# A change to a kernel

A Trainium2 kernel in raw Bass. Each change is traced through the code before it is run; then its result is given, and at the end why.

## The inputs

From the reference program:

~~~python
kernel_name = 'mk_conv_preact_d2_conv_nhwc384_r2_4deea0'
~~~

The reference program's inputs, by name, type and shape:

~~~text
x: float32 [16, 56, 56, 192]
L0_conv_W_attn: float32 [192, 54]
L0_conv_b_attn: float32 [54]
L0_conv_W_v: float32 [192, 192]
L0_conv_b_v: float32 [192]
L0_conv_W_proj: float32 [192, 192]
L0_conv_b_proj: float32 [192]
L1_conv_qkv_weight: float32 [576, 192]
L1_conv_qkv_bias: float32 [576]
L1_conv_proj_weight: float32 [192, 192]
L1_conv_proj_bias: float32 [192]
L1_conv_rel_pos_bias_table: float32 [169, 12]
~~~

## The kernel

This version passes the check below. Parts that the changes do not touch are left out, as marked.

~~~python
from contextlib import ExitStack
import numpy as np
import concourse.bass as bass
from concourse import mybir
F32 = mybir.dt.float32
BF16 = mybir.dt.bfloat16
ALU = mybir.AluOpType
ACT = mybir.ActivationFunctionType
AX = mybir.AxisListType
B, H, W, C = 16, 56, 56, 192
HALF = C // 2
EPS = 1e-5
GROUP = C // 32
NP = B // 2
T = 3
LO, HI = slice(0, 64), slice(64, 128)
ORDER = (0, 2, 1)
# ... lines 18 to 25 left out
CHUNKS = H // ROWS
LAST = CHUNKS - 1
CT = ROWS * W
TT = 112
NT = CT // TT
# ... lines 31 to 42 left out
WS, SHIFT = 7, 3
NH, HD = 12, 16
NW = W // WS
N = WS * WS
RT = NW * N
PAIRS = NW // 2
SLOT = 64
HP = NH // 2
NTAB = 2 * WS - 1
XP = W + SHIFT
STEPS = 2 * PAIRS
AHEAD = 2
SOFTS = 2 * AHEAD
TURNS = NW * PAIRS
QUERIES = SLOT + N
EDGE = 3 * N + SLOT
ONE = 16
R0, R1, R2 = 4, 5, 6
# ... lines 61 to 66 stand in the diff
    ctx = ExitStack()
    with ctx:
        def sb(name, shape, dt=F32):
            return ctx.enter_context(nc.sbuf_tensor(name, shape, dt))
        def sem(name):
            return ctx.enter_context(nc.semaphore(name))
        ident = sb("ident", [128, 128])
        identb = sb("identb", [128, 128], BF16)
        gm = sb("gm", [128, 7, 128])
        sel = sb("sel", [QK * SPLITS, KK, 128], BF16)
        wa_s = sb("wa_s", [128, T, 64])
        wv_s = sb("wv_s", [128, T, C])
        wp_s = sb("wp_s", [128, T, C])
        wt = sb("wt", [128, T, 3 * C])
        wot = sb("wot", [128, T, C])
        mid = sb("mid", [128, 4, 128])
        relb = sb("relb", [128, 4, NH * N])
        ba_s = sb("ba_s", [128, 1])
        bias = sb("bias", [128, 6, T])
        qb = sb("qb", [128, T])
        kb = sb("kb", [128, T, 2])
        me = sb("me", [128, 2])
        bout = sb("bout", [128, T])
        eps_s = sb("eps_s", [128, 1])
        table_t = sb("table_t", [128, 1])
# ... lines 92 to 97 stand in the diff
        mu0 = sb("mu0", [128, T])
        gd = sb("gd", [128, T, 2])
        gsq = sb("gsq", [128, T])
        gstd = sb("gstd", [128, T])
        ga = sb("ga", [128, T])
        gb = sb("gb", [128, T])
        mx = sb("mx", [128, SOFTS, NH])
        sm = sb("sm", [128, SOFTS, NH])
        rc = sb("rc", [128, SOFTS, NH])
        vbd1 = sb("vbd1", [2 * N, NW, 2, C])
        ot = sb("ot", [TT, NT, 2 * C])
# ... lines 109 to 125 left out
        vbd0, xw = plan(s_base, ("vbd0", [2 * N, NW, 2, C], F32), ("xw", [128, 2, T, RT], F32))
# ... lines 127 to 134 left out
        xin, sp_, pt, yt, fin, xr = plan(
# ... lines 136 to 139 left out
        P = ctx.enter_context(nc.psum_tensor("P", [128, 8, 512], F32))
# ... lines 141 to 143 left out
        zeroed = sem("zeroed"); rel_zero = sem("rel_zero"); zeroed_ba = sem("zeroed_ba"); idents = sem("idents"); w_cast = sem("w_cast")
# ... lines 145 to 147 left out
        x_turned = sem("x_turned"); x_kept = sem("x_kept"); x_stat = sem("x_stat")
# ... lines 149 to 160 left out
        xw_first = sem("xw_first"); xw_ok = sem("xw_ok"); xr_ok = sem("xr_ok"); vs_zero = sem("vs_zero"); stage_due = sem("stage_due")
        q_mm = sem("q_mm"); q_kept = sem("q_kept"); k_mm = sem("k_mm"); k_kept = sem("k_kept")
# ... lines 163 to 165 left out
        p_turned = sem("p_turned"); p_kept = sem("p_kept"); y_mm = sem("y_mm"); y_kept = sem("y_kept")
        out_mm = sem("out_mm"); fin_ok = sem("fin_ok"); fin_wrap = sem("fin_wrap"); ot_mm = sem("ot_mm"); ot_kept = sem("ot_kept")
        out_in = [sem(f"out_in{t}") for t in range(NT)]
# ... lines 169 to 180 left out
        def pair_after(w, p, n):
            return divmod(PAIRS * w + p + n, PAIRS)
        NW_IN, NLIN, NGM, NSEL, NBIAS = 4, 12, 10, 6, 26
        col = lambda v: v.rearrange("(p a) -> p a", a=1)
        @block.sync
        def _(sp):
# ... lines 187 to 216 left out
            sp.wait_ge(zeroed, 2)
# ... lines 218 to 231 left out
            sp.wait_ge(zeroed, 3)
# ... lines 233 to 238 left out
            with sp.Fori(0, NP) as i:
# ... lines 240 to 252 left out
                def store(w, t):
                    R = NW * i + w
                    sp.wait_ge(ot_kept, ONE + NT * R + t + 1)
# ... lines 256 to 284 left out
        def _(pe):
# ... lines 286 to 332 left out
            def values_wide(bank):
                first, second = wide((bank, bank + 2), wv_s, 0, xn, CT)
                first.then_inc(v_mm, 1)
                second.then_inc(v_mm, 1)
# ... lines 337 to 341 left out
            def values_outer(j, bank):
                col = 64 if j else 0
# ... lines 344 to 365 left out
            for c in range(CHUNKS):
                pe.wait_ge(x_in[c % 2], ONE + 32 * (c // 2 + 1))
                for j in range(T):
                    pe.wait_ge(x_kept, ONE + T * (c - 1) + j + 1)
# ... lines 370 to 385 left out
            pe.wait_ge(x_kept, ONE + T * CHUNKS)
# ... lines 387 to 393 left out
            middle(5, wot, 0, 2, bias[:, 4, :].unsqueeze(2), 1).then_inc(bout_mm, 1)
# ... lines 395 to 398 left out
            with pe.Fori(0, NP) as i:
                G0 = CHUNKS * i
                def reps(c, n):
# ... lines 402 to 407 left out
                    for b, (k, j) in enumerate(OPS[n]):
                        col = (c % 2) * T * CT + j * CT
# ... lines 410 to 422 left out
                def project_outer(j):
                    col = 64 if j else 0
# ... lines 425 to 435 left out
                def prepare(c, n):
                    G = G0 + c
                    if n < 2:
                        if c == 0 and n == 0:
                            pe.wait_ge(ot_kept, ONE + NT * NW * i)
# ... lines 441 to 533 left out
                def first_keys(banks, n):
                    a, b, src = P[:, banks[0], 0:n], P[:, banks[1], 0:n], xw[:, 0, :, 0:n]
                    pe.wait_ge(xw_first, ONE + 2 * i + 1)
                    mm(a, wt[LO, 1, C:C + 128], src[LO, 1], start=True, stop=False)
                    mm(b, wt[HI, 1, C + 64:C + 192], src[HI, 1], start=True, stop=False)
                    pe.wait_ge(xw_zero, ONE + i + 1)
                    mm(a, wt[:, 0, C:C + 128], src[:, 0], start=False, stop=True).then_inc(kh_mm, 1)
                    pe.wait_ge(xw_first, ONE + 2 * i + 2)
                    mm(b, wt[:, 2, C + 64:C + 192], src[:, 2], start=False, stop=True).then_inc(kh_mm, 1)
                    middle(2, wt, C, 1, src, n).then_inc(kh_mm, 1)
                def first_queries(banks, bank, n):
                    src = xw[:, 0, :, 0:n]
                    first, second = wide(banks, wt, 0, src, n)
# ... lines 547 to 578 stand in the diff
                    third.then_inc(out_mm, 1)
                def window_values(w, h):
                    src, v = xw[:, w % 2, :, :], slice(2 * C, 3 * C)
                    tok = lambda p: slice((2 * h + p) * 2 * N, (2 * h + p + 1) * 2 * N)
                    out_of = lambda bank, p: P[0:2 * N, bank, p * C:(p + 1) * C]
                    for p in range(2):
                        mm(out_of(R0, p), src[LO, 1, tok(p)], wt[LO, 1, v], start=(p == 0), stop=False)
                        mm(out_of(R1, p), src[HI, 1, tok(p)], wt[HI, 1, v], start=(p == 0), stop=False)
                    for bank, j in ((R0, 0), (R1, 2)):
                        for p in range(2):
                            last = mm(out_of(bank, p), src[:, j, tok(p)], wt[:, j, v], start=False, stop=(p == 1))
                        last.then_inc(vv_mm, 1)
                def scores(w, p):
# ... lines 592 to 597 left out
                    elif p == (2 if w == 0 else 0):
                        pe.wait_ge(q_kept, ONE + T * (NW * i + w + 1))
                        pe.wait_ge(k_kept, ONE + T * (NW * i + w + 1))
                    for n in range(T):
                        for half in range(2):
                            for r in range(4):
                                j = COLUMN[r // 2][n]
                                rows = slice(32 * r, 32 * r + 32)
# ... lines 606 to 610 left out
                def turn_probs(w, p):
                    D = TURNS * i + PAIRS * w + p
                    pe.wait_ge(t_add, ONE + min(2 * (PAIRS * w + p + AHEAD), 2 * TURNS) + 2 * TURNS * i)
# ... lines 614 to 621 left out
                def attend(w, p):
# ... lines 623 to 627 left out
                    pe.wait_ge(y_kept, ONE + D)
                    for n in range(T):
                        for e in range(2):
                            for half in range(2):
                                for r in range(4):
# ... lines 633 to 637 left out
                                    col = j * 2 * N + half * N
# ... lines 639 to 647 left out
                def turn_next(w, j, bank):
                    c = w - 1
                    if j == 0:
                        pe.wait_ge(x_in[c % 2], ONE + 32 * ((4 - c % 2) * (i + 1) + c // 2 + 1))
# ... lines 652 to 658 stand in the diff
                            begin_keys(1)
                            end_keys(1)
                        elif p == 2:
# ... lines 662 to 695 stand in the diff
                    if w == 0:
                        if p == 0:
                            pe.wait_ge(vs_kept, ONE + 4 * (R + 1))
                            pe.wait_ge(xw_ok, ONE + T * ((NW - 1) * i + 1))
                            begin_queries(1)
                            end_queries(1)
                        elif p == 1:
                            pe.wait_ge(k_kept, ONE + T * (R + 2))
                            window_values(1, 0)
                        elif p == 3:
                            pe.wait_ge(vs_kept, ONE + 4 * (R + 2))
# ... lines 707 to 723 stand in the diff
                        pe.wait_ge(ot_kept, ONE + NT * (R - 1) + 1)
                        pe.wait_ge(xw_ok, ONE + T * ((NW - 1) * i + w + 2))
                        begin_queries(w + 2)
                    else:
                        pe.wait_ge(ot_kept, ONE + NT * (R - 1) + 1)
                        turn_out(w - 1, 1, R2)
                        pe.wait_ge(vs_kept, ONE + 4 * (R + 2))
                        turn_out(w - 1, 2, R0)
                        turn_out(w - 1, 3, R1)
                def between_last(p):
                    w, Gn = NW - 1, CHUNKS * (i + 1)
                    R = NW * i + w
                    x_count = ONE + T * (CHUNKS * (i + 1) + w - 1)
                    if p == 0:
                        pe.wait_ge(y_kept, ONE + PAIRS * R)
                        turn_next(w, 0, Y_BANK)
                        pe.wait_ge(ot_kept, ONE + NT * (R - 2) + 3)
                        turn_next(w, 1, R0)
                        pe.wait_ge(ot_kept, ONE + NT * (R - 2) + 4)
                        turn_next(w, 2, R1)
                        pe.wait_ge(x_kept, x_count + 1)
                    elif p == 1:
                        end_out(w - 1)
                        pe.wait_ge(fin_ok, ONE + T * (R - 1) + 1)
# ... lines 748 to 751 left out
                    else:
                        pe.wait_ge(ot_kept, ONE + NT * (R - 1) + 2)
                        turn_out(w - 1, 2, R1)
                        turn_out(w - 1, 3, R2)
                def after_last(p):
                    w, Gn = NW - 1, CHUNKS * (i + 1)
                    R = NW * i + w
                    x_count = ONE + T * (CHUNKS * (i + 1) + w - 1)
                    if p == 0:
                        pe.wait_ge(ot_kept, ONE + NT * (R - 1))
                        pe.wait_ge(x_kept, x_count + 3)
                        begin_out(w - 1)
                    elif p == 1:
                        group_variances(2 * i + 2, R0)
                    elif p == 2:
                        turn_out(w - 1, 0, R1)
                        turn_out(w - 1, 1, R2)
                        turn_logits(Gn, NEXT_BANK)
                def window_row(w):
                    for p in range(PAIRS):
                        turn_probs(w, p)
                        if w < NW - 1:
                            between(w, p)
                        else:
                            between_last(p)
# ... lines 777 to 782 stand in the diff
                        else:
                            after_last(p)
                first_keys((0, 1), EDGE)
                first_queries((R0, R1), R2, EDGE)
                pe.wait_ge(vs_zero, ONE + 3 * i + 3)
                scores(0, 0)
                window_values(0, 0)
                scores(0, 1)
# ... lines 791 to 797 stand in the diff
                window_values(0, 1)
                for w in range(NW):
                    window_row(w)
# ... lines 801 to 805 left out
                pe.wait_ge(ot_kept, ONE + NT * R)
                begin_out(w, (R1, R2), Y_BANK)
                end_out(w, (R1, R2), Y_BANK)
# ... lines 809 to 814 left out
                pe.wait_ge(ot_kept, ONE + NT * R + 1)
                turn_out(w, 3, R1)
        @block.scalar
        def _(act):
# ... lines 819 to 825 left out
            def keep_x(image, c, j, bank):
                act.wait_ge(x_turned, ONE + T * (CHUNKS * image + c) + j + 1)
                go(xa[:, j, c * ROWS:(c + 1) * ROWS, 0:W],
                   P[:, bank, 0:CT].rearrange("p (r n) -> p r n", n=W), ACT.Copy).then_inc(x_kept, 1)
# ... lines 830 to 867 left out
            act.wait_ge(zeroed, 4)
# ... lines 869 to 887 left out
            with act.Fori(0, NP) as i:
# ... lines 889 to 929 left out
                go(xw[:, 0, 0, :].rearrange("p (w r c) -> p w r c", r=WS, c=WS),
                   xa[:, 0, SHIFT:SHIFT + WS, SHIFT:XP].rearrange("p r (w c) -> p w r c", c=WS), ACT.Identity,
                   bias=gb[:, 0:1], scale=ga[:, 0:1]).then_inc(xw_zero, 1)
                def keep_first_queries(n, bank):
                    j = ORDER[n]
                    act.wait_ge(qh_mm, ONE + T * i + n + 1)
                    go(qs[:, 0, j, 0:EDGE], P[:, bank, 0:EDGE], ACT.Identity, bias=qb[:, j:j + 1]).then_inc(qh_kept, 1)
                def keep_first_keys(n, bank):
                    j = ORDER[n]
                    act.wait_ge(kh_mm, ONE + T * i + n + 1)
                    go(kbd[:, 0, j, 0, 0:EDGE], P[:, bank, 0:EDGE], ACT.Identity, bias=kb[:, j, 0:1], scale=me[:, 0:1])
# ... lines 941 to 952 stand in the diff
                       ).then_inc(k_kept, 1)
                def keep_window_values(w, h, m, bank):
                    R = NW * i + w
                    act.wait_ge(vv_mm, ONE + 4 * R + 2 * h + m + 1)
                    act.wait_ge(v_in[h], ONE + 64 * R)
                    src = P[0:2 * N, bank, 0:2 * C].rearrange("p (a c e d) -> p a c e d", a=2, e=2, d=HD)
                    for e in range(2):
                        dst = vs[:, h, e, :, m, :].rearrange("p a (c e d) -> p a c e d", e=2, d=HD)
                        last = go(dst[:, :, :, e, :], src[:, :, :, e, :], ACT.Copy)
                    last.then_inc(vs_kept, 1)
                def exp_step(w, p, m):
                    S = 2 * (TURNS * i + PAIRS * w + p) + m
                    b = (2 * p + m) % SOFTS
                    act.wait_ge(t_sub, ONE + S + 1)
                    go(sp_[:, b, :], sp_[:, b, :], ACT.Exp).then_inc(p_exp, 1)
                def keep_probs(w, p, m):
                    D = TURNS * i + PAIRS * w + p
                    act.wait_ge(p_turned, ONE + 2 * D + m + 1)
                    if m == 0:
                        act.wait_ge(y_mm, ONE + 2 * D)
                    src = P[0:2 * N, 2 * m:2 * m + 2, :].rearrange("p b (g n) -> p (b g) n", n=SLOT)[:, 0:NH, 0:N]
                    go(pt[:, m, :, :, :].rearrange("p g h n -> p (g h) n"), src, ACT.Copy).then_inc(p_kept, 1)
                def keep_out(w, t, bank):
                    R = NW * i + w
                    n = OTOK[t]
                    act.wait_ge(ot_mm, ONE + NT * R + t + 1)
                    act.wait_ge(out_in[t], ONE + 16 * (STORES[t] * i + w))
                    go(ot[0:n, t, :], P[0:n, bank, 0:2 * C], ACT.Copy).then_inc(ot_kept, 1)
                def keep_next(w, j, bank):
                    act.wait_ge(xr_ok, ONE + T * (NW * i + w + 1))
                    keep_x(i + 1, w - 1, j, bank)
                def early(w, p):
# ... lines 985 to 998 stand in the diff
                def late(w, p):
# ... lines 1000 to 1039 stand in the diff
                    keep_out(w - 2, 2, R0)
# ... lines 1041 to 1063 stand in the diff
                    keep_out(w - 1, 1, R2)
                    keep_probs(w, 3, 0)
                    keep_probs(w, 3, 1)
                    exps(Gn, NEXT_BANK)
                    keep_out(w - 1, 2, R1)
                    keep_out(w - 1, 3, R2)
                    act.wait_ge(border_ok, ONE + i + 2)
                    keep_values(Gn, 0, 0, ORDER[0], 0)
                    back(Gn, 0, NEXT_BANK)
                    keep_values(Gn, 0, 1, ORDER[1], 0)
# ... lines 1074 to 1078 left out
                    keep_out(w, 1, R2)
                    keep_weights(Gn, 0, 1, NEXT_BANK)
                    keep_out(w, 2, Y_BANK)
# ... lines 1082 to 1084 left out
                for n, bank in enumerate((R0, R1, R2)):
                    keep_first_queries(n, bank)
                load_table(4 * i + 3, ACT.Exp)
                act.wait_ge(vs_zero, ONE + 3 * i + 2)
                for m in range(2):
# ... lines 1090 to 1101 stand in the diff
                    window_row(w)
                last_row()
        @block.vector
        def _(dve):
            tt, ts, red = nc.vector.tensor_tensor, nc.vector.tensor_scalar, nc.vector.tensor_reduce
            nc.vector.memset(sp_[:, 0, :], 0.0).then_inc(rel_zero, 1)
            nc.vector.memset(mid[:], 0.0).then_inc(mid_ok, 1)
            dve.wait_ge(idents, 3)
            red(me[:], ident[:].rearrange("p (a e d) -> p e a d", e=2, d=HD), AX.XY, ALU.add).then_inc(me_ok, 1)
            def stat_x(image, c, tiles):
                for j in tiles:
                    dve.wait_ge(x_kept, ONE + T * (CHUNKS * image + c) + j + 1)
                    nc.vector.bn_stats(stats[:, j, c, :], xa[:, j, c * ROWS:(c + 1) * ROWS, 0:W]).then_inc(x_stat, 1)
# ... lines 1115 to 1119 left out
            def deviate(g, bank):
# ... lines 1121 to 1125 left out
                tt(gdev[:], gdev[:], gdev[:], ALU.mult).then_inc(g_dev, 1)
                dve.wait_ge(g_dev, ONE + 3 * g + 3)
                tt(gsq[:], gdev[:], mv[:, :, 1], ALU.add).then_inc(g_sq, 1)
            def coefficients(g):
# ... lines 1130 to 1132 left out
                nc.vector.scalar_tensor_tensor(out=gb[:], in0=gmean[:], scalar=-1.0, in1=ga[:],
                                               op0=ALU.mult, op1=ALU.mult).then_inc(g_ready, 1)
# ... lines 1135 to 1142 left out
            def soft_shift(G, bank):
                dve.wait_ge(s_max, ONE + G + 1)
                dve.wait_ge(s_exp, ONE + G)
                tt(by_image(ssh[:], KK), logit(bank),
                   most.unsqueeze(3).to_broadcast([TT, 2 * NT, OHEADS, KK]), ALU.subtract).then_inc(s_sub, 1)
            def soft_sum(G, bank):
                dve.wait_ge(s_exp, ONE + G + 1)
                red(ssum[:], by_head(P[0:TT, bank, 0:SOFT]), AX.X, ALU.add).then_inc(s_sum, 1)
                dve.wait_ge(s_sum, ONE + G + 1)
                nc.vector.reciprocal(srec[:], ssum[:]).then_inc(s_rec, 1)
            def soft_split(G, step, bank):
                if step == 0:
# ... lines 1155 to 1157 left out
                    tt(comb[:, :, 0, :].rearrange("p n (h k) -> p n h k", h=TH),
                       P[0:TT, bank, 0:SOFT].rearrange("p (n h k) -> p n h k", h=TH, k=KK),
                       heads(srec[:]).unsqueeze(3).to_broadcast([TT, NT * T, TH, KK]), ALU.mult).then_inc(s_norm, 1)
# ... lines 1161 to 1172 left out
            for k, (w, col0) in enumerate(((wt, 0), (wt, C), (wot, 0), (wv_s, 0))):
                nc.vector.tensor_copy(mid[LO, k, 0:64], w[LO, 1, col0 + 128:col0 + 192]).then_inc(mid_ok, 1)
                nc.vector.tensor_copy(mid[HI, k, 64:128], w[HI, 1, col0:col0 + 64]).then_inc(mid_ok, 1)
# ... lines 1176 to 1178 left out
            ts(qb[:], bias[:, 2, :], HD ** -0.5, None, ALU.mult).then_inc(wscaled, 1)
            dve.wait_ge(me_ok, 1)
            tt(kb[:], bias[:, 3, :].unsqueeze(2).to_broadcast([128, T, 2]),
               me[:].unsqueeze(1).to_broadcast([128, T, 2]), ALU.mult).then_inc(wscaled, 1)
            dve.wait_ge(rel_in, 16 * (1 + 2 * WS))
            for v in range(4):
                tt(relb[:, v, :].rearrange("p (h k) -> p h k", h=NH),
                   rel_raw[:, ::-1, :].rearrange("p k h -> p h k"),
                   mask_s[:, v, :].unsqueeze(1).to_broadcast([128, NH, N]), ALU.add).then_inc(rel_ok, 1)
# ... lines 1188 to 1193 left out
            tt(bout[:], P[:, 4:7, 0], bias[:, 5, :], ALU.add).then_inc(bout_ok, 1)
# ... lines 1195 to 1199 left out
            def two_taps(c, k):
                one, two = tap_rows(c, k, 2), tap_rows(c, k + 1, 2)
# ... lines 1202 to 1204 left out
            with dve.Fori(0, NP) as i:
# ... lines 1206 to 1210 left out
                def product(c, n):
# ... lines 1212 to 1239 left out
                    tt(by_row(dst), by_row(P[:, b:b + len(op), 0:CT]), val, ALU.mult).then_inc(prod_ok, 1)
# ... lines 1241 to 1265 left out
                def finish_last():
                    G = G0 + LAST
                    six, seven = prod[:, SLOT_OF[6], :, :], prod[:, SLOT_OF[7], :, :]
                    two, one = P[:, 0:2, 0:CT], P[:, 2, 0:CT]
                    dve.wait_ge(prod_ok, ONE + NOPS * (G + 1) - 1)
                    tt(two, two, seven[:, 0:2, :], ALU.add).then_inc(tail_ok, 1)
                    dve.wait_ge(prod_ok, ONE + NOPS * (G + 1))
                    tt(one, one, seven[:, 2, :], ALU.add).then_inc(tail_ok, 1)
                    dve.wait_ge(tail_ok, ONE + TAIL * i + 1)
                    tt(two, two, six[:, 0:2, :], ALU.add).then_inc(tail_ok, 1)
                    dve.wait_ge(tail_ok, ONE + TAIL * i + 2)
                    tt(one, one, six[:, 2, :], ALU.add).then_inc(tail_ok, 1)
                    dve.wait_ge(o_mm, ONE + T * G)
                    dve.wait_ge(padd_ok, ONE + PADD * (G + 1))
                    for j in (1, 0, 2):
                        dve.wait_ge(tail_ok, ONE + TAIL * i + (3 if j < 2 else 4))
                        tt(y0[:, j, :], P[:, j, 0:CT], psum_p[:, j, :], ALU.add).then_inc(tail_ok, 1)
                def deviations(part):
# ... lines 1284 to 1289 left out
                    tt(gdev[:, tiles], gd[:, tiles, 0], gd[:, tiles, 0], ALU.mult).then_inc(e_dev, 1)
                    dve.wait_ge(e_dev, ONE + 2 * n + 2)
                    tt(gd[:, tiles, 1], gdev[:, tiles], mv[:, tiles, 1], ALU.add).then_inc(e_sq, 1)
                def moments():
# ... lines 1294 to 1298 left out
                    tt(gdev[:], gmean[:], gmean[:], ALU.mult).then_inc(g_two, 1)
                    dve.wait_ge(g_two, ONE + 3 * i + 2)
                    tt(gsq[:], square, gdev[:], ALU.subtract).then_inc(g_two, 1)
                    tt(gmean[:], gmean[:], mu0[:], ALU.add).then_inc(g_dev, 3)
# ... lines 1303 to 1305 left out
                dve.wait_ge(ot_mm, ONE + NT * NW * i)
# ... lines 1307 to 1322 left out
                for j in (1, 2):
                    rows = xa[:, j, SHIFT:SHIFT + WS, SHIFT:XP].rearrange("p r (w c) -> p w r c", c=WS)
                    ts(xw[:, 0, j, :].rearrange("p (w r c) -> p w r c", r=WS, c=WS), rows,
                       ga[:, j:j + 1], gb[:, j:j + 1], ALU.mult, ALU.add).then_inc(xw_first, 1)
                def score_bias(w, p, m):
# ... lines 1328 to 1333 left out
                    tt(by_bank(sp_[:, b, :]), P[:, 2 * m:2 * m + 2, 0:T * 2 * N].rearrange("p r (n k) -> p r n k", n=T),
                       by_bank(relb[:, kind, :]), ALU.add).then_inc(t_add, 1)
# ... lines 1336 to 1341 left out
                def prob_sum(w, p, m):
                    S = 2 * (TURNS * i + PAIRS * w + p) + m
                    b = (2 * p + m) % SOFTS
                    dve.wait_ge(p_exp, ONE + S + 1)
                    red(sm[:, b, :], sp_[:, b, :].rearrange("p (h k) -> p h k", h=NH), AX.X,
                        ALU.add).then_inc(p_sum, 1)
                    dve.wait_ge(p_sum, ONE + S + 1)
                    nc.vector.reciprocal(rc[:, b, :], sm[:, b, :]).then_inc(p_rec, 1)
                def keep_y(w, p):
                    R = NW * i + w
                    dve.wait_ge(y_mm, ONE + STEPS * R + 2 * p + 2)
                    nc.vector.tensor_copy(yt[:, w % 2, :, p * 2 * N:(p + 1) * 2 * N],
                                          P[:, Y_BANK, 0:T * 2 * N].rearrange("p (j n) -> p j n", j=T)
# ... lines 1355 to 1361 stand in the diff
                    tt(fin[:, j, SHIFT:SHIFT + RT].rearrange("p (r w c) -> p w r c", w=NW, c=WS), by_window(P[:, bank, 0:RT]),
                       by_window(xr[:, w % 2, j, :]), ALU.add).then_inc(fin_ok, 1)
                    if n == T - 1:
                        dve.wait_ge(fin_ok, ONE + T * (R + 1))
                        wrap = lambda c: fin[:, :, c:c + RT].rearrange("p j (r n) -> p j r n", n=W)[:, :, :, 0:SHIFT]
                        nc.vector.tensor_copy(wrap(0), wrap(W)).then_inc(fin_wrap, 1)
                def ahead(w, p):
                    w2, p2 = pair_after(w, p, AHEAD)
                    if w2 < NW:
                        score_bias(w2, p2, 0)
                        score_max(w2, p2, 0)
                        score_bias(w2, p2, 1)
                    keep_y(w, p)
                    if w2 < NW:
                        score_max(w2, p2, 1)
# ... lines 1377 to 1404 stand in the diff
                    score_bias(w, 3, 0)
                    score_max(w, 3, 0)
                    score_bias(w, 3, 1)
# ... lines 1408 to 1415 stand in the diff
                    soft_max(Gn, NEXT_BANK)
                    soft_shift(Gn, NEXT_BANK)
                    keep_y(w, 3)
                    soft_sum(Gn, NEXT_BANK)
# ... lines 1420 to 1434 stand in the diff
                for w in range(NW - 1):
                    window_row(w)
                last_row()
        @block.gpsimd
        def _(pool):
# ... lines 1440 to 1445 left out
            for s in counted:
                pool.sem_inc(s, ONE)
            pool.memset(wa_s[:], 0.0).then_inc(zeroed, 1)
# ... lines 1449 to 1455 stand in the diff
                pool.dma_start(dst[HI, 1], v[0:64]).then_inc(bias_in, 16)
                pool.dma_start(dst[:, 2], v[64:192]).then_inc(bias_in, 16)
            pool.wait_ge(zeroed_ba, 1)
            pool.dma_start(ba_s[0:LOGITS, :], col(ba)).then_inc(bias_in, 16)
            pool.dma_start(ba_s[64:64 + LOGITS, :], col(ba)).then_inc(bias_in, 16)
            for j, v in ((0, bv), (4, bqkv[2 * C:3 * C]), (2, bqkv[0:C]), (3, bqkv[C:2 * C]), (5, bo), (1, bp)):
                bias_tiles(bias[:, j, :].unsqueeze(2), col(v))
# ... lines 1463 to 1469 left out
            with pool.Fori(0, NP) as i:
                G0 = CHUNKS * i
                slot = lambda k: prod[:, SLOT_OF[k], :, :]
                def merge(c, n):
# ... lines 1474 to 1476 left out
                    pool.dma_start(slot(2 * n), slot(2 * n + 1), accum_op=ALU.add).then_inc(merged[n], 16)
                def add(c, n, k):
# ... lines 1479 to 1513 left out
                tt(psum_p[:], psum_p[:], slot(4), ALU.add).then_inc(padd_ok, PADD - 1)
                pool.wait_ge(prod_ok, ONE + NOPS * (G0 + CHUNKS))
                pool.sem_inc(stage_due, 1)
                pool.memset(qs[:, :, :, RT:RT + SLOT - N], 0.0).then_inc(vs_zero, 1)
# ... lines 1518 to 1521 left out
                pool.memset(fin[:, :, RT:NT * TT], 0.0).then_inc(vs_zero, 1)
# ... lines 1523 to 1527 left out
                by_window = lambda ap: ap.rearrange("p (w r c) -> p w r c", r=WS, c=WS)
                def rows(w, j):
                    return xa[:, j, WS * w + SHIFT:WS * w + SHIFT + WS, SHIFT:XP].rearrange(
                        "p r (w c) -> p w r c", c=WS)
                def stage_norm(w, j):
                    R = NW * i + w
                    if w >= 2:
                        pool.wait_ge(vv_mm, ONE + 4 * (R - 1))
                        pool.sem_inc(stage_due, 1)
                    pool.tensor_scalar(by_window(xw[:, w % 2, j, :]), rows(w, j), ga[:, j:j + 1], gb[:, j:j + 1],
                                       ALU.mult, ALU.add).then_inc(xw_ok, 1)
                def stage_residual(w, j):
# ... lines 1540 to 1547 stand in the diff
                    pool.wait_ge(t_max, ONE + S + 1)
                    tt(per_head(sp_[:, b, :]), per_head(sp_[:, b, :]), spread(mx[:, b, :]),
                       ALU.subtract).then_inc(t_sub, 1)
                def normalize_step(w, p, m):
                    S = 2 * (TURNS * i + PAIRS * w + p) + m
                    b = (2 * p + m) % SOFTS
                    pool.wait_ge(p_rec, ONE + S + 1)
                    tt(per_head(sp_[:, b, :]), per_head(sp_[:, b, :]), spread(rc[:, b, :]),
                       ALU.mult).then_inc(p_norm, 1)
# ... lines 1557 to 1578 stand in the diff
                    stage_residual(0, j)
                shift_step(0, 0, 0)
# ... lines 1581 to 1587 stand in the diff
                for h in range(2):
                    pool.wait_ge(v_in[h], ONE + 64 * NW * (i + 1))
# ... lines 1590 to 1594 left out
def _constants():
    sel = np.zeros((SPLITS, 3, KK, KK, 3, C // OHEADS), np.float32)
# ... lines 1597 to 1632 left out
~~~

## The check

Each version is built for the chip and then run in the instruction-level simulator with its race detector on. The run must end, and the outputs must be finite and agree with the reference within bounds. A version can fail by a data race, a semaphore race, a deadlock, NaN or inf, wrong values, a read of memory that it has not written, or a refusal by the build. The simulator fills memory that was never written with NaN and refuses most reads of bytes that still belong to an earlier tile.

## Change 1, to the kernel above

~~~diff
--- before.py
+++ after.py
@@ -61,6 +61,7 @@
 Y_BANK, SOFT_BANK, FIRST_BANK, NEXT_BANK = 7, 7, 3, 4
 V_BANK = 4
 COLUMN = ((0, 2, 1), (1, 0, 2))
+ROW_ORDER, ROW_BANKS = (0, 1, 2), (R0, R2, R1)
 OTOK = [min(TT, RT - TT * t) for t in range(NT)]
 STORES = [NW + (t == (H - SHIFT - WS * (NW - 1)) // 2) for t in range(NT)]
 def mixer(nc, x, wa, ba, wv, bv, wp, bp, wqkv, bqkv, wo, bo, table, sel_in, gmat_in, mask_in, out):
@@ -92,6 +93,7 @@
         xa = sb("xa", [128, T, XP, XP])
         stats = sb("stats", [128, T, CHUNKS, 6])
         fence = sb("fence", [128, 1])
+        one = sb("one", [128, 1])
         mv = sb("mv", [128, T, 2])
         gdev = sb("gdev", [128, T])
         gmean = sb("gmean", [128, T])
@@ -547,32 +549,34 @@
                     first.then_inc(qh_mm, 1)
                     second.then_inc(qh_mm, 1)
                     middle(bank, wt, 0, 0, src, n).then_inc(qh_mm, 1)
-                def begin(banks, bank, w, col, src, n):
+                def begin(banks, bank, w, col, src, n, freed=None):
                     a, b = P[:, banks[0], 0:n], P[:, banks[1], 0:n]
                     mm(P[LO, bank, 0:n], w[:, 0, col + 128:col + 192], src[:, 0], start=True, stop=False)
                     mm(P[HI, bank, 0:n], w[:, 2, col:col + 64], src[:, 2], start=True, stop=False)
+                    if freed is not None:
+                        pe.wait_ge(*freed)
                     mm(a, w[LO, 1, col:col + 128], src[LO, 1], start=True, stop=False)
                     mm(b, w[HI, 1, col + 64:col + 192], src[HI, 1], start=True, stop=False)
                     return mm(a, w[:, 0, col:col + 128], src[:, 0], start=False, stop=True)
                 def end(banks, bank, w, col, k, src, n):
                     b = P[:, banks[1], 0:n]
-                    second = mm(b, w[:, 2, col + 64:col + 192], src[:, 2], start=False, stop=True)
-                    return second, mm(P[:, bank, 0:n], mid[:, k, :], src[:, 1], start=False, stop=True)
+                    second = mm(P[:, bank, 0:n], mid[:, k, :], src[:, 1], start=False, stop=True)
+                    return second, mm(b, w[:, 2, col + 64:col + 192], src[:, 2], start=False, stop=True)
                 def begin_queries(w, lo=0, bank=R2):
                     begin((R0, R1), bank, wt, 0, xw[:, w % 2, :, lo:RT], RT - lo).then_inc(q_mm, 1)
                 def end_queries(w, lo=0, bank=R2):
                     second, third = end((R0, R1), bank, wt, 0, 0, xw[:, w % 2, :, lo:RT], RT - lo)
                     second.then_inc(q_mm, 1)
                     third.then_inc(q_mm, 1)
-                def begin_keys(w, lo=0):
-                    begin((R0, R1), R2, wt, C, xw[:, w % 2, :, lo:RT], RT - lo).then_inc(k_mm, 1)
+                def begin_keys(w, lo=0, freed=None):
+                    begin((R0, R1), R2, wt, C, xw[:, w % 2, :, lo:RT], RT - lo, freed).then_inc(k_mm, 1)
                 def end_keys(w, lo=0):
                     second, third = end((R0, R1), R2, wt, C, 1, xw[:, w % 2, :, lo:RT], RT - lo)
                     second.then_inc(k_mm, 1)
                     third.then_inc(k_mm, 1)
-                def begin_out(w, banks=(R0, R1), bank=R2):
+                def begin_out(w, banks=(R0, R1), bank=R2, freed=None):
                     pe.wait_ge(y_kept, ONE + PAIRS * (NW * i + w + 1))
-                    begin(banks, bank, wot, 0, yt[:, w % 2, :, :], RT).then_inc(out_mm, 1)
+                    begin(banks, bank, wot, 0, yt[:, w % 2, :, :], RT, freed).then_inc(out_mm, 1)
                 def end_out(w, banks=(R0, R1), bank=R2):
                     second, third = end(banks, bank, wot, 0, 2, yt[:, w % 2, :, :], RT)
                     second.then_inc(out_mm, 1)
@@ -652,7 +656,6 @@
                     turn_x(c, j, bank)
                 def between(w, p):
                     R = NW * i + w
-                    x_count = ONE + T * (CHUNKS * (i + 1) + w - 1)
                     if w == 0:
                         if p == 1:
                             pe.wait_ge(q_kept, ONE + T * (R + 2))
@@ -662,34 +665,36 @@
                             pe.wait_ge(vs_kept, ONE + 4 * (R + 1) + 2)
                             window_values(1, 1)
                     elif p == 0:
+                        end_queries(w + 1)
                         if w >= 2:
                             pe.wait_ge(y_kept, ONE + PAIRS * R)
                             turn_out(w - 2, 1, Y_BANK)
-                        end_queries(w + 1)
-                        if w >= 2:
                             pe.wait_ge(q_kept, ONE + T * (R + 1) + 1)
                             turn_out(w - 2, 2, R0)
-                            pe.wait_ge(ot_kept, ONE + NT * (R - 2) + 2)
                     elif p == 1:
+                        end_keys(w + 1)
                         if w >= 2:
                             pe.wait_ge(y_kept, ONE + PAIRS * R + 1)
                             turn_out(w - 2, 3, Y_BANK)
-                        end_keys(w + 1)
-                        pe.wait_ge(k_kept, ONE + T * (R + 1) + 1)
-                        turn_next(w, 0, R0)
-                        if w >= 2:
-                            pe.wait_ge(ot_kept, ONE + NT * (R - 2) + 4)
                     elif p == 2:
+                        end_out(w - 1)
                         pe.wait_ge(y_kept, ONE + PAIRS * R + 2)
-                        turn_next(w, 1, Y_BANK)
-                        end_out(w - 1)
+                        turn_next(w, 0, Y_BANK)
                         pe.wait_ge(fin_ok, ONE + T * (R - 1) + 1)
-                        turn_next(w, 2, R0)
-                        pe.wait_ge(x_kept, x_count + 2)
+                        turn_next(w, 1, R0)
                     else:
                         pe.wait_ge(vs_kept, ONE + 4 * (R + 1) + 2)
                         window_values(w + 1, 1)
                         turn_out(w - 1, 0, R2)
+                        pe.wait_ge(y_kept, ONE + PAIRS * R + 3)
+                        turn_next(w, 2, Y_BANK)
+                def y_bank_free(w, p):
+                    R = NW * i + w
+                    x_count = ONE + T * (CHUNKS * (i + 1) + w - 1)
+                    if w >= 2 and p < 2:
+                        pe.wait_ge(ot_kept, ONE + NT * (R - 2) + 2 * (p + 1))
+                    elif w >= 1 and p >= 2:
+                        pe.wait_ge(x_kept, x_count + (1 if p == 2 else 3))
                 def after(w, p):
                     R = NW * i + w
                     x_count = ONE + T * (CHUNKS * (i + 1) + w - 1)
@@ -707,17 +712,16 @@
                             pe.wait_ge(xw_ok, ONE + T * ((NW - 1) * i + 2))
                             begin_queries(2)
                     elif p == 0:
-                        pe.wait_ge(q_kept, ONE + T * (R + 2))
+                        pe.wait_ge(q_kept, ONE + T * (R + 1) + 2)
                         if w >= 2:
                             pe.wait_ge(ot_kept, ONE + NT * (R - 2) + 3)
-                        begin_keys(w + 1)
+                        begin_keys(w + 1, freed=(q_kept, ONE + T * (R + 2)))
                     elif p == 1:
-                        pe.wait_ge(k_kept, ONE + T * (R + 2))
-                        pe.wait_ge(x_kept, x_count + 1)
-                        begin_out(w - 1)
+                        pe.wait_ge(k_kept, ONE + T * (R + 1) + 2)
+                        begin_out(w - 1, freed=(k_kept, ONE + T * (R + 2)))
                     elif p == 2:
-                        pe.wait_ge(fin_ok, ONE + T * (R - 1) + 2)
-                        pe.wait_ge(x_kept, x_count + 3)
+                        pe.wait_ge(fin_ok, ONE + T * (R - 1) + 3)
+                        pe.wait_ge(x_kept, x_count + 2)
                         window_values(w + 1, 0)
                     elif w < NW - 2:
                         pe.wait_ge(vs_kept, ONE + 4 * (R + 2))
@@ -777,6 +781,8 @@
                         w2, p2 = pair_after(w, p, AHEAD)
                         if w2 < NW:
                             scores(w2, p2)
+                        if w < NW - 1:
+                            y_bank_free(w, p)
                         attend(w, p)
                         if w < NW - 1:
                             after(w, p)
@@ -791,7 +797,7 @@
                 pe.wait_ge(vs_kept, ONE + 4 * NW * i + 2)
                 begin_keys(0, EDGE)
                 end_keys(0, EDGE)
-                pe.wait_ge(k_kept, ONE + T * NW * i + 2)
+                pe.wait_ge(k_kept, ONE + T * NW * i + 3)
                 begin_queries(0, EDGE, Y_BANK)
                 end_queries(0, EDGE, Y_BANK)
                 pe.wait_ge(q_kept, ONE + T * NW * i + 3)
@@ -941,12 +947,12 @@
                     go(kbd[:, 0, j, 1, 0:EDGE], P[:, bank, 0:EDGE], ACT.Identity, bias=kb[:, j, 1:2], scale=me[:, 1:2]
                        ).then_inc(kh_kept, 1)
                 def keep_queries(w, n, bank, lo=0):
-                    j = ORDER[n]
+                    j = ROW_ORDER[n]
                     act.wait_ge(q_mm, ONE + T * (NW * i + w) + n + 1)
                     go(qs[:, w % 2, j, lo:RT], P[:, bank, 0:RT - lo], ACT.Identity, bias=qb[:, j:j + 1]
                        ).then_inc(q_kept, 1)
                 def keep_keys(w, n, bank, lo=0):
-                    j = ORDER[n]
+                    j = ROW_ORDER[n]
                     act.wait_ge(k_mm, ONE + T * (NW * i + w) + n + 1)
                     go(kbd[:, w % 2, j, 0, lo:RT], P[:, bank, 0:RT - lo], ACT.Identity, bias=kb[:, j, 0:1], scale=me[:, 0:1])
                     go(kbd[:, w % 2, j, 1, lo:RT], P[:, bank, 0:RT - lo], ACT.Identity, bias=kb[:, j, 1:2], scale=me[:, 1:2]
@@ -985,14 +991,14 @@
                     if w == 0:
                         if p == 1:
                             for n in range(T):
-                                keep_queries(1, n, (R0, R1, R2)[n])
+                                keep_queries(1, n, ROW_BANKS[n])
                         elif p == 2:
                             for m in range(2):
                                 keep_window_values(1, 0, m, (R0, R1)[m])
                     elif p == 0:
-                        keep_queries(w + 1, 0, R0)
+                        keep_queries(w + 1, 0, ROW_BANKS[0])
                     elif p == 1:
-                        keep_keys(w + 1, 0, R0)
+                        keep_keys(w + 1, 0, ROW_BANKS[0])
                     elif p == 3:
                         for m in range(2):
                             keep_window_values(w + 1, 0, m, (R0, R1)[m])
@@ -1000,40 +1006,39 @@
                     if w == 0:
                         if p == 1:
                             for n in range(T):
-                                keep_keys(1, n, (R0, R1, R2)[n])
+                                keep_keys(1, n, ROW_BANKS[n])
                         elif p == 2:
                             for m in range(2):
                                 keep_window_values(1, 1, m, (R0, R1)[m])
                     elif p == 0:
                         if w >= 2:
                             keep_out(w - 2, 1, Y_BANK)
-                        keep_queries(w + 1, 1, R1)
-                        keep_queries(w + 1, 2, R2)
+                        keep_queries(w + 1, 1, ROW_BANKS[1])
                         if w >= 2:
                             keep_out(w - 2, 2, R0)
+                        keep_queries(w + 1, 2, ROW_BANKS[2])
                     elif p == 1:
                         if w >= 2:
                             keep_out(w - 2, 3, Y_BANK)
-                        keep_keys(w + 1, 1, R1)
-                        keep_keys(w + 1, 2, R2)
-                        keep_next(w, 0, R0)
+                        keep_keys(w + 1, 1, ROW_BANKS[1])
+                        keep_keys(w + 1, 2, ROW_BANKS[2])
                     elif p == 2:
-                        keep_next(w, 1, Y_BANK)
-                        keep_next(w, 2, R0)
+                        keep_next(w, 0, Y_BANK)
+                        keep_next(w, 1, R0)
                     else:
-                        for m in range(2):
-                            keep_window_values(w + 1, 1, m, (R0, R1)[m])
+                        keep_window_values(w + 1, 1, 0, R0)
+                        keep_window_values(w + 1, 1, 1, R1)
                         keep_out(w - 1, 0, R2)
+                        keep_next(w, 2, Y_BANK)
                 def window_row(w):
                     for p in range(PAIRS):
                         early(w, p)
                         keep_probs(w, p, 0)
                         keep_probs(w, p, 1)
                         w1, p1 = pair_after(w, p, 1)
+                        exp_step(w1, p1, 0)
                         exp_step(w1, p1, 1)
                         late(w, p)
-                        w2, p2 = pair_after(w, p, 2)
-                        exp_step(w2, p2, 0)
                 def last_row():
                     w, Gn = NW - 1, CHUNKS * (i + 1)
                     keep_out(w - 2, 1, R2)
@@ -1041,23 +1046,24 @@
                     keep_out(w - 2, 3, R1)
                     keep_probs(w, 0, 0)
                     keep_probs(w, 0, 1)
-                    exp_step(w, 1, 1)
                     keep_next(w, 0, Y_BANK)
                     keep_next(w, 1, R0)
+                    exp_step(w, 1, 0)
                     keep_next(w, 2, R1)
-                    exp_step(w, 2, 0)
+                    exp_step(w, 1, 1)
                     keep_probs(w, 1, 0)
                     keep_probs(w, 1, 1)
+                    exp_step(w, 2, 0)
                     exp_step(w, 2, 1)
                     load_table(4 * i + 4, ACT.Sqrt)
                     deviation(2 * i + 2, R0)
                     load_table(4 * i + 5, ACT.Exp)
-                    exp_step(w, 3, 0)
                     keep_probs(w, 2, 0)
+                    keep_probs(w, 2, 1)
                     act.wait_ge(g_ready, ONE + 2 * i + 3)
                     act.wait_ge(y_mm, ONE + STEPS * (NW * i + w))
                     normalize(Gn, 0)
-                    keep_probs(w, 2, 1)
+                    exp_step(w, 3, 0)
                     exp_step(w, 3, 1)
                     keep_logits(Gn, NEXT_BANK)
                     keep_out(w - 1, 0, R1)
@@ -1090,12 +1096,11 @@
                     keep_window_values(0, 0, m, (R0, R1)[m])
                 exp_step(0, 0, 0)
                 keep_keys(0, 0, R0, EDGE)
-                keep_keys(0, 1, R1, EDGE)
                 exp_step(0, 0, 1)
-                keep_keys(0, 2, R2, EDGE)
-                for n, bank in enumerate((R0, R1, Y_BANK)):
+                keep_keys(0, 1, R2, EDGE)
+                keep_keys(0, 2, R1, EDGE)
+                for n, bank in enumerate((R0, Y_BANK, R1)):
                     keep_queries(0, n, bank, EDGE)
-                exp_step(0, 1, 0)
                 for m in range(2):
                     keep_window_values(0, 1, m, (R0, R1)[m])
                 for w in range(NW - 1):
@@ -1355,7 +1360,7 @@
                                           ).then_inc(y_kept, 1)
                 def finish(w, n, bank):
                     R = NW * i + w
-                    j = ORDER[n]
+                    j = ROW_ORDER[n]
                     dve.wait_ge(out_mm, ONE + T * R + n + 1)
                     dve.wait_ge(xr_ok, ONE + T * (R + 1))
                     by_window = lambda ap: ap.rearrange("p (w r c) -> p w r c", r=WS, c=WS)
@@ -1377,28 +1382,27 @@
                 def window_row(w):
                     for p in range(PAIRS):
                         w1, p1 = pair_after(w, p, 1)
-                        if w >= 1 and p == 3:
-                            finish(w - 1, 2, R2)
+                        if w >= 1 and p == 2:
+                            finish(w - 1, 0, ROW_BANKS[0])
+                            finish(w - 1, 1, ROW_BANKS[1])
+                        elif w >= 1 and p == 3:
+                            finish(w - 1, 2, ROW_BANKS[2])
+                        elif w >= 2 and p == 0:
+                            stat_x(i + 1, w - 2, (0, 1))
+                        elif w >= 2:
+                            stat_x(i + 1, w - 2, (2,))
                         prob_sum(w1, p1, 0)
-                        if w >= 1 and p == 2:
-                            finish(w - 1, 0, R0)
                         prob_sum(w1, p1, 1)
-                        if w >= 2 and p == 0:
-                            stat_x(i + 1, w - 2, (1, 2))
-                        elif w >= 1 and p == 2:
-                            finish(w - 1, 1, R1)
-                        elif w >= 1 and p == 3:
-                            stat_x(i + 1, w - 1, (0,))
                         ahead(w, p)
                 def last_row():
                     w, Gn = NW - 1, CHUNKS * (i + 1)
+                    stat_x(i + 1, w - 2, range(T))
                     prob_sum(w, 1, 0)
                     prob_sum(w, 1, 1)
-                    stat_x(i + 1, w - 2, (1, 2))
                     ahead(w, 0)
                     stat_x(i + 1, w - 1, range(T))
                     aggregate(2 * i + 2, x_stat, T * CHUNKS * (i + 2))
-                    finish(w - 1, 0, R0)
+                    finish(w - 1, 0, ROW_BANKS[0])
                     prob_sum(w, 2, 0)
                     prob_sum(w, 2, 1)
                     deviate(2 * i + 2, R0)
@@ -1408,8 +1412,8 @@
                     keep_y(w, 1)
                     score_max(w, 3, 1)
                     coefficients(2 * i + 2)
-                    finish(w - 1, 1, R1)
-                    finish(w - 1, 2, R2)
+                    finish(w - 1, 1, ROW_BANKS[1])
+                    finish(w - 1, 2, ROW_BANKS[2])
                     prob_sum(w, 3, 0)
                     prob_sum(w, 3, 1)
                     keep_y(w, 2)
@@ -1420,15 +1424,15 @@
                     for step in range(3):
                         soft_split(Gn, step, NEXT_BANK)
                     finish(w, 0, R1)
-                    finish(w, 1, R2)
-                    finish(w, 2, Y_BANK)
+                    finish(w, 1, Y_BANK)
+                    finish(w, 2, R2)
                 score_bias(0, 0, 0)
                 score_max(0, 0, 0)
                 score_bias(0, 0, 1)
                 score_max(0, 0, 1)
                 prob_sum(0, 0, 0)
+                prob_sum(0, 0, 1)
                 score_bias(0, 1, 0)
-                prob_sum(0, 0, 1)
                 score_max(0, 1, 0)
                 score_bias(0, 1, 1)
                 score_max(0, 1, 1)
@@ -1449,7 +1453,9 @@
             pool.memset(ba_s[:], 0.0).then_inc(zeroed_ba, 1)
             pool.memset(gm[:], 0.0).then_inc(zeroed, 1)
             pool.memset(self32[:], 0.0).then_inc(zeroed, 1)
+            pool.memset(one[:], 1.0)
             pool.memset(eps_s[:], EPS).then_inc(zeroed, 1)
+            pool.wait_ge(zeroed, 4)
             def bias_tiles(dst, v):
                 pool.dma_start(dst[:, 0], v[0:128]).then_inc(bias_in, 16)
                 pool.dma_start(dst[LO, 1], v[128:192]).then_inc(bias_in, 16)
@@ -1540,8 +1546,8 @@
                     R = NW * i + w
                     pool.wait_ge(fin_ok, ONE + T * (NW * i + max(w - 1, 0)))
                     pool.sem_inc(stage_due, 1)
-                    pool.tensor_scalar(by_window(xr[:, w % 2, j, :]), rows(w, j), bout[:, j:j + 1], None,
-                                       ALU.add).then_inc(xr_ok, 1)
+                    pool.tensor_scalar(by_window(xr[:, w % 2, j, :]), rows(w, j), one[:], bout[:, j:j + 1],
+                                       ALU.mult, ALU.add).then_inc(xr_ok, 1)
                 def shift_step(w, p, m):
                     S = 2 * (TURNS * i + PAIRS * w + p) + m
                     b = (2 * p + m) % SOFTS
@@ -1557,22 +1563,24 @@
                 def window_row(w):
                     for p in range(PAIRS):
                         w1, p1 = pair_after(w, p, 1)
-                        w2, p2 = pair_after(w, p, 2)
+                        if w == NW - 1 and p == 0:
+                            stage_residual(w, 2)
                         if w1 < NW:
+                            shift_step(w1, p1, 0)
                             shift_step(w1, p1, 1)
-                            normalize_step(w1, p1, 0)
-                        if p == 0 and w > 0:
+                        if p == 0 and 0 < w < NW - 1:
                             stage_residual(w, 2)
+                        elif p in (1, 2) and w + 2 < NW:
+                            stage_norm(w + 2, 2 * p - 2)
                         elif p == 3 and w < NW - 1:
                             stage_residual(w + 1, 0)
                         if w1 < NW:
+                            normalize_step(w1, p1, 0)
                             normalize_step(w1, p1, 1)
-                        if p < T and w + 2 < NW:
-                            stage_norm(w + 2, p)
-                        elif p == 3 and w < NW - 1:
+                        if p == 3 and w < NW - 1:
                             stage_residual(w + 1, 1)
-                        if w2 < NW:
-                            shift_step(w2, p2, 0)
+                        elif p == 1 and w + 2 < NW:
+                            stage_norm(w + 2, 1)
                 for j in range(T):
                     stage_norm(1, j)
                 for j in range(T):
@@ -1581,7 +1589,6 @@
                 shift_step(0, 0, 1)
                 normalize_step(0, 0, 0)
                 normalize_step(0, 0, 1)
-                shift_step(0, 1, 0)
                 for w in range(NW):
                     window_row(w)
                 pool.wait_ge(sc_mm, ONE + TURNS * (i + 1))
~~~

### Trace

1. Hunks in order.
 - `ROW_ORDER`, `ROW_BANKS` = (R0,R2,R1) = (4,6,5).
 - New SBUF tensor `one` [128,1].
 - PE `begin` gains a late wait `freed`. `end` issues the middle tile before b.
 - PE `between`/`after`: `turn_next` moves to Y, R0, Y at p=2,2,3. New `y_bank_free`. Waits on q_kept, k_kept, fin_ok, x_kept change.
 - Prologue k_kept wait becomes +3.
 - ACT: keeps follow the new order, both exps of a pair run in one turn, and `last_row` and the prologue are reordered.
 - DVE: finish and stat_x move, last banks become (R1,Y,R2), prologue order changes.
 - Pool: `one` memset, wait zeroed 4, two-op residual, reordered `window_row`, `shift_step(0,1,0)` dropped.

2. Tile, bank and count agreement. `begin` returns a (bank R0, tile 0) as increment 1. `end` gives `mid` in R2 (tile 1) as 2, and b in R1 (tile 2) as 3. The keeps use j=0,1,2 with R0,R2,R1, which matches. The row-0 edge queries have the middle in Y and b in R1, and ACT reads `(R0, Y_BANK, R1)`. The last out has a=R1, b=R2, middle=Y, and DVE finishes R1,Y,R2. `first_queries` and `first_keys` still use ORDER and were not altered.

3. Is a bank overwritten before its reader ends in `begin_keys`? Take w=3, i=0, R=3. `q_kept` ≥ ONE+14 covers R0 and R2. `ot_kept` ≥ ONE+NT+3 covers `turn_out(1,2,R0)`. The first two matmuls write R2 only, then `freed` waits ONE+15, which is the keep of R1, before a and b. `begin_out` is the same with k_kept +2, then all three. R0 has no `turn_next` at p=1 any more, so dropping the x_count+1 wait is consistent.

4. `window_values(w+1,0)` writes R0 and R1. R1 is now finish n=2, so `fin_ok` +3 is the right count. R0 last held `turn_next(w,1,R0)`, covered by `x_kept` x_count+2. Could +3 deadlock? DVE `finish(w-1,2)` stands at the start of p=3, behind `ahead(w,2)`. That needs `scores(w+1,0)` and `attend(w,2)`, both issued on PE before `after(w,2)`. It also needs out_mm 3, from `end_out` in `between(w,2)`. No cycle.

5. Y bank, w=3, R=3.
 - p=0: y_kept 4R, `turn_out(1,1,Y)`, then `attend` after ot_kept NT·(R-2)+2.
 - p=1: y_kept 4R+1, `turn_out(1,3,Y)`, +4.
 - p=2: y_kept 4R+2, `turn_next(3,0,Y)`, x_count+1.
 - p=3: y_kept 4R+3, `turn_next(3,2,Y)`, x_count+3.

 For w=1, p<2 there is no turn in Y and no wait. For w=0 the edge query in Y is covered by `q_kept` +3. The last row keeps its old wait x_count+1.

6. Does `attend` waiting on ACT `late(w,p)` close a ring? `late` follows `exp_step(w1,p1,0)` and `(…,1)`. These need t_sub from Pool's first two shifts of that turn. Those need t_max from DVE `ahead(w,p-1)`, whose `keep_y(w,p-1)` needs the previous attend only. `keep_probs` needs turn_probs, issued before. `keep_out(w-1,0,R2)` at p=3 needs the complete finish of w-1, which DVE does before its prob_sum. No ring.

7. DVE at p=2 puts finish 0 and 1 before `prob_sum(w,3,…)`. out_mm 1 came in `after(w,1)`, and 2 is the first new matmul of `end_out` in `between(w,2)`. From DVE, `turn_probs(w,2)` needs only p_rec and t_add of earlier turns. xr_ok for row w-1 ended at Pool (w-1,0). fin being overwritten: `turn_out(w-2,3)` precedes `begin_out(w-1)` on PE, and the Trainium skill's TensorE page states matmuls complete in program order, so out_mm covers that read.

8. R2 at `turn_out(w-1,0,R2)`: this bank is now finish n=1. `turn_out`'s own wait is left out. It reads all three tiles of fin, including the wrap that follows finish n=2, so the same count that served n=2 in R2 covers n=1.

9. stat_x: row 2 does chunk 0 (tiles 0,1 at p=0, tile 2 at p=1), row 6 chunk 4, last row chunks 5 and 6. Seven chunks, 21 counts, as `T * CHUNKS` needs. Chunk w-2's last tile is kept in ACT `late(w-1,3)`, which depends on no later DVE work.

10. Pool. Shift order is (0,0,0),(0,0,1) in the prologue, then (0,1,0),(0,1,1) in row 0 p=0, up to (7,3,1). Every step occurs once and in S order, and so do the ACT exps, `last_row` included. `stage_norm(w+2, 2*p-2)` gives tiles 0 and 2, and tile 1 ends p=1. Its vv_mm wait names values of row w, already issued. Residual (7,2) stands first, so ACT `keep_next(7,…)` gets xr_ok. Residual (w+1,0) waits for finish(w-1,2), which DVE runs at the top of p=3. Pool has by then released both shifts that DVE's next prob_sum needs.

11. xa overwrite: at row 6 chunk 5 writes rows 40 to 47, while row 7 staging reads 52 and up. Row w's own rows are guarded by xr_ok, issued after its norm. The rc and sm slots: prob_sum S follows p_exp S, which follows Pool shift S, which still follows normalize S-4.

12. `one`: `pool.memset(one[:], 1.0)` carries no increment. Is its read ordered? zeroed gets wa_s, gm, self32, eps_s = 4, and eps_s is the later instruction. `pool.wait_ge(zeroed, 4)` holds until all eight cores finish eps_s. The Trainium skill's GPSIMD page says a core starts N+1 only after its share of N, so the `one` share of each core is done too. The reader is the same engine on the same partitions. Operands are [128,1] fp32 in SBUF like `ga`/`gb` in `stage_norm`, and x·1+bout equals x+bout. The local names `one` in `finish_last` and `two_taps` stay in those functions. The tensor itself is 4 bytes per partition.

13. Prologue. ACT `keep_keys(0,0)` before `exp_step(0,0,1)` needs begin_keys, gated only by vs_kept +2, which ACT raised earlier. DVE `prob_sum(0,0,1)` before `score_bias(0,1,0)` therefore completes. `begin_queries` reuses R0 and R1, and R1 is now keep 3, so k_kept +3 is exact.

14. last_row. ACT `keep_probs(7,2,1)` before g_ready needs turn_probs(7,2), whose t_add bound of 64 is met by `score_bias(7,3,1)`, ahead of `coefficients` on DVE. `exp_step(7,3,0)` after normalize is needed only by prob_sum(7,3,0), which stands after coefficients. Lines 748 to 751 are left out; the visible `turn_out(w-1, …, R1)` uses there follow the full finish.

15. Weighing: counts, banks and waits moved together, and no ring was found. The riskiest new access is `window_values(w+1,0)` into R1, closed by `fin_ok … + 3`. Next is `one`, closed by the zeroed wait. What remains is left-out code. The forecast is a pass.

Verdict before the run: it passes the check (chance of passing: 84 in 100).

### Result

The version passed the check. It also gave the right result on a Trainium2 chip.

## Why change 1 passed

A near version deadlocked:

~~~text
DeadlockException: Deadlock detected!
simulate(): machine quiescent with 11 timeline(s) still parked — deadlock:
  Core 0: ACT waits for PL, PL waits for DVE, DVE waits for ACT.
  The program has branches, so an instruction said to be still to come may never run.
  Core 0: ACT is stuck at I-12061 (FusedRegOps, just before kernel.py:834): xr_ok (Sem175) is 39 and must be >= 40. PL I-11027 (TensorScalarPtr, kernel.py:1549) adds 1 on each pass of its loop, and PL is stuck in that loop at I-11685; 23 more instructions would add to it.
[cut]
~~~

From that version to this one:

~~~diff
--- before.py
+++ after.py
@@ -1564,9 +1564,11 @@
                     for p in range(PAIRS):
                         w1, p1 = pair_after(w, p, 1)
+                        if w == NW - 1 and p == 0:
+                            stage_residual(w, 2)
                         if w1 < NW:
                             shift_step(w1, p1, 0)
                             shift_step(w1, p1, 1)
-                        if p == 0 and w > 0:
-                            stage_residual(w, 1)
+                        if p == 0 and 0 < w < NW - 1:
+                            stage_residual(w, 2)
                         elif p in (1, 2) and w + 2 < NW:
                             stage_norm(w + 2, 2 * p - 2)
@@ -1576,6 +1578,6 @@
                             normalize_step(w1, p1, 0)
                             normalize_step(w1, p1, 1)
-                        if p == 0 and w > 0:
-                            stage_residual(w, 2)
+                        if p == 3 and w < NW - 1:
+                            stage_residual(w + 1, 1)
                         elif p == 1 and w + 2 < NW:
                             stage_norm(w + 2, 1)
~~~

The tightest place is the start of the last row. ACT now runs `keep_next(w, 0, Y_BANK)` and `keep_next(w, 1, R0)` before `exp_step(w, 1, 0)`. Each `keep_next` waits for `xr_ok` ≥ `ONE + T * (NW * i + w + 1)`, which is 16 + 24 = 40 at i = 0, w = 7.

The near version stops with `xr_ok` at 39. Rows 0 to 6 give 21 residuals, and (7,0) and (7,1) make 23. The missing one is `stage_residual(7, 2)`, which there stood after `normalize_step(7, 1, 0)` and `(7, 1, 1)`. Those wait for `p_rec`, which DVE's `prob_sum(7, 1, …)` raises after `p_exp`, and ACT raises that in the `exp_step(7, 1, …)` behind its blocked `keep_next`. This is the ACT, PL, DVE ring. The printed part of the message does not name the Pool wait, but the code leaves only the `p_rec` one. With `xr_ok` at 39 Pool has issued (7,1), and (7,2) has the same `fin_ok` wait that (7,1) already passed.

The passing version issues (7,1) at p = 3 of row 6, and (7,2) under `if w == NW - 1 and p == 0:` before any turn-1 step. Its own wait, `fin_ok` ≥ 16 + 18, is met by row 5's finish, which DVE runs in row 6. The rule is from the code: no engine may hold back the 24th residual behind work that needs an exp ACT issues later.

The trace in hindsight. The forecast was right. Step 10 decided it with "Residual (7,2) stands first", but never followed the ring through `normalize_step(7, 1, 0)`. Step 6 sought rings only in ordinary rows, and step 15 ranked `window_values(w+1,0)` as riskiest, not this place.

Step 13 is false in "gated only by vs_kept +2": on PE `begin_keys(0, EDGE)` also stands behind `scores(0, 1)`. Its conclusion survives, as DVE has both `score_bias(0, 0, …)` earlier.

Steps 7 (what `turn_probs` waits on), 8 (`turn_out`'s wait) and 14 (last-row R1 uses) rested on left-out lines. The check run settles these for the simulator. The chip run gave the right result with `one` written without an increment; the order argued in step 12 agrees with it.

To carry over. When a consumer's wait is moved ahead of its own later signals, here ACT's `keep_next` ahead of `exp_step`, count which producer instruction meets the wait. Then check that nothing before it on the producer's queue needs those later signals, treating the last row separately.
